# A change to a kernel

A Trainium2 kernel in raw Bass. Each change is traced through the code before it is run; then its result is given, and at the end why.

## The inputs

The reference program's inputs, by name, type and shape:

~~~text
x: float32 [16, 128, 512]
ctx_1024: float32 [16, 128, 256]
fside_BxSx2_0: float32 [16, 128, 2]
L0_attn_W_Q: float32 [16, 512, 128]
L0_attn_b_Q: float32 [16, 128]
L0_attn_W_K: float32 [16, 512, 128]
L0_attn_b_K: float32 [16, 128]
L0_attn_W_V: float32 [16, 512, 128]
L0_attn_b_V: float32 [16, 128]
L0_attn_W_O: float32 [16, 128, 512]
L0_attn_b_O: float32 [512]
L0_xattn_Wq: float32 [512, 512]
L0_xattn_Wkv: float32 [256, 1024]
L0_xattn_Wout: float32 [512, 512]
L0_xattn_bout: float32 [512]
L0_ffn_router_w: float32 [32, 512]
L0_ffn_e_bias: float32 [32]
L0_ffn_W_gate: float32 [32, 512, 256]
L0_ffn_W_up: float32 [32, 512, 256]
L0_ffn_W_down: float32 [32, 256, 512]
L0_ffn_shared_gate: float32 [512, 512]
L0_ffn_shared_up: float32 [512, 512]
L0_ffn_shared_down: float32 [512, 512]
L1_attn_weight_qkv: float32 [1536, 512]
L1_attn_weight_out: float32 [512, 512]
L1_xattn_Wq: float32 [512, 2048]
L1_xattn_Wk: float32 [256, 2048]
L1_xattn_Wv: float32 [256, 2048]
L1_xattn_Wo: float32 [2048, 512]
L1_xattn_gq: float32 [128]
L1_xattn_gk: float32 [128]
L1_ffn_gate_w: float32 [8, 512]
L1_ffn_gate_proj: float32 [8, 352, 512]
L1_ffn_up_proj: float32 [8, 352, 512]
L1_ffn_down_proj: float32 [8, 512, 352]
~~~

## The kernel

This version passes the check below. Parts that the changes do not touch are left out, as marked.

~~~python
from contextlib import ExitStack
import numpy as np
import concourse.bass as bass
from concourse import mybir
from concourse.alu_op_type import AluOpType
F32 = mybir.dt.float32
F32R = mybir.dt.float32r
I32 = mybir.dt.int32
U32 = mybir.dt.uint32
ALU = mybir.AluOpType
ACT = mybir.ActivationFunctionType
AX = mybir.AxisListType
P = 128
D = 512
C = D // P
B = 16
# ... lines 17 to 19 left out
def done(n):
    return n + 1 + LEAD
# ... lines 22 to 25 left out
        self.nc, self.ctx, self.name, self.used = nc, ctx, name, []
# ... lines 27 to 31 left out
    def sbuf(self, name, shape, dt=F32):
        return self.ctx.enter_context(self.nc.sbuf_tensor(f"{self.name}_{name}", shape, dt))
# ... lines 34 to 36 left out
    def sems(self, *names):
        return [self.sem(n) for n in names]
def head_start(engine, *sems):
    for s in sems:
        engine.sem_inc(s, LEAD)
def carry_wait(engine, still):
    engine.memset(still[:], 0.0)
def heads(ap, n):
    return ap.rearrange("p (h d) -> p h d", h=n)
def split_product(nc, ps, a_hi, a_lo, b_hi, b_lo, start=True, stop=True):
    nc.tensor.matmul(ps, a_lo, b_hi, start=start, stop=False)
    nc.tensor.matmul(ps, a_hi, b_lo, start=False, stop=False)
    return nc.tensor.matmul(ps, a_hi, b_hi, start=False, stop=stop)
def wide_attention(nc, name, psum, ident, x_src, x_dst, w_dram, rope=None, rms=None, background=None, keep=None):
    G, H = 4, 4
    KC = C if rope else w_dram["ctxT"].shape[2]
    KINDS = "qkvo"
    QK = "qk" if rope else "kq"
    with ExitStack() as ctx:
        st = Stage(nc, ctx, name)
        pQ, pK, pV, pA, pB, pS, pP, pO = psum
        rows_of = {"q": C, "k": KC, "v": KC, "o": H}
        raw = st.sbuf("raw", [P, 3, C, D])
        RAW = {"q": 0, "k": 1, "v": 2, "o": 0}
        hi = {n: st.sbuf(f"w{n}_hi", [P, rows_of[n], D], F32R) for n in KINDS}
        lo = {n: st.sbuf(f"w{n}_lo", [P, rows_of[n], D], F32R) for n in KINDS}
        xin = st.sbuf("xin", [P, D])
        xall = st.sbuf("xall", [P, B, D])
        x_hi = st.sbuf("x_hi", [P, 2, C, P], F32R)
        x_lo = st.sbuf("x_lo", [P, 2, C, P], F32R)
# ... lines 67 to 72 left out
        qT = st.sbuf("qT", [P, H, P])
        kT = st.sbuf("kT", [P, H, P])
        v = st.sbuf("v", [P, 2, D])
        probT = st.sbuf("probT", [P, H, P])
        z_hi = st.sbuf("z_hi", [P, H, P], F32R)
        z_lo = st.sbuf("z_lo", [P, H, P], F32R)
# ... lines 79 to 84 left out
        nmax = st.sbuf("nmax", [P, H])
        rsum = st.sbuf("rsum", [P, H])
        rinv = st.sbuf("rinv", [P, H])
# ... lines 88 to 112 left out
        pe_x, pe_q, pe_k, pe_v = st.sems("pe_x", "pe_q", "pe_k", "pe_v")
        pe_qt, pe_kt, pe_s, pe_pt, pe_z, pe_o = st.sems("pe_qt", "pe_kt", "pe_s", "pe_pt", "pe_z", "pe_o")
        pe_used = {"q": pe_q, "k": pe_k, "v": pe_v, "o": pe_o}
        act_x, act_qt, act_kt, act_e, act_z, act_pt, act_hi = st.sems(
            "act_x", "act_qt", "act_kt", "act_e", "act_z", "act_pt", "act_hi")
        v_tq, v_tk, v_q, v_k, v_v = st.sems("v_tq", "v_tk", "v_q", "v_k", "v_v")
        v_aq, v_ak, v_sm, v_nm, v_nb, v_zl, v_ri, v_p = st.sems("v_aq", "v_ak", "v_sm", "v_nm", "v_nb", "v_zl", "v_ri", "v_p")
        v_y, v_st, v_mv, v_yn = st.sems("v_y", "v_st", "v_mv", "v_yn")
        g_q, g_k, g_mq, g_mk, g_rq, g_rk, g_x, g_c, g_ve, g_rs, g_lo = st.sems(
            "g_q", "g_k", "g_mq", "g_mk", "g_rq", "g_rk", "g_x", "g_c", "g_ve", "g_rs", "g_lo")
# ... lines 123 to 187 left out
            def store(b):
                if keep is None:
                    sp.wait_ge(v_yn, done(b))
                    sp.dma_start(x_dst[b], yall[:, b, :]).then_inc(out_st, 16)
# ... lines 192 to 228 left out
            def take_z(u):
                act.wait_ge(pe_z, done(u))
                act.wait_ge(pe_o, done(u - 1))
                nc.scalar.copy(z_hi[:], pA[:, :]).then_inc(act_z, 1)
# ... lines 233 to 312 left out
            def residual(b):
                if rope:
                    nc.gpsimd.tensor_tensor(yall[:, b, :], yall[:, b, :], bo[:], ALU.add).then_inc(g_x, 1)
            def norm(b):
                pool.wait_ge(v_mv, done(b))
                nc.gpsimd.tensor_tensor(rstd[:], mv[:, 1:2], eps[:], ALU.add).then_inc(g_ve, 1)
                pool.wait_ge(g_ve, done(b))
                nc.gpsimd.tensor_tensor(rstd[:], rstd[:], mhalf[:, 0:1], ALU.pow).then_inc(g_rs, 1)
# ... lines 321 to 418 left out
            def normed(b):
                dve.wait_ge(g_rs, done(b))
                nc.vector.tensor_scalar(yall[:, b, :], yall[:, b, :], mv[:, 0:1], rstd[:], ALU.subtract, ALU.mult).then_inc(v_yn, 1)
# ... lines 422 to 426 left out
                    nc.vector.tensor_tensor(sm[:], heads(pS[:, :], H), tab["mask"][:].unsqueeze(1).to_broadcast([P, H, P]),
                                            ALU.add).then_inc(v_sm, 1)
# ... lines 429 to 463 left out
        def _(pe):
# ... lines 465 to 473 left out
            def project(n, ps, a_hi, a_lo, g, b, par, sem):
                ready(n, g, b)
                for c in range(rows_of[n]):
                    step = split_product(nc, ps[:, :], a_hi[:, par, c, :], a_lo[:, par, c, :], hi[n][:, c, :], lo[n][:, c, :],
                                         start=c == 0, stop=c == rows_of[n] - 1)
                step.then_inc(sem, 1)
# ... lines 480 to 496 left out
            def probs_v(u, par):
                pe.wait_ge(act_pt, done(u))
                pe.wait_ge(v_v, done(u))
                for j in range(H):
                    step = nc.tensor.matmul(pA[:, P * j:P * j + P], v[:, par, P * j:P * j + P], probT[:, j, :],
                                            start=True, stop=True)
                step.then_inc(pe_z, 1)
            def output(g, b):
# ... lines 505 to 551 left out
            turn_k(0)
            each_unit(pe, slot)
# ... lines 554 to 560 stand in the diff
    W = 32
    NBLK = NH * W // P
    ROUNDS = NBLK // 4
# ... lines 564 to 573 stand in the diff
        hi = {n: st.sbuf(f"w{n}_hi", [P, rows_of[n], D], F32R) for n in KINDS}
        lo = {n: st.sbuf(f"w{n}_lo", [P, rows_of[n], D], F32R) for n in KINDS}
        xin = st.sbuf("xin", [P, D])
        xres = st.sbuf("xres", [P, D])
        x_hi = st.sbuf("x_hi", [P, C, P], F32R)
        x_lo = st.sbuf("x_lo", [P, C, P], F32R)
        qs = st.sbuf("qs", [P, NH, W])
        ks = st.sbuf("ks", [P, NH, W])
# ... lines 582 to 590 stand in the diff
        z_lo = st.sbuf("z_lo", [P, C, P], F32R)
        rinv = st.sbuf("rinv", [P, 2, HB])
# ... lines 593 to 596 left out
        rstd = st.sbuf("rstd", [P, 1])
        mhalf = st.sbuf("mhalf", [P, 1])
# ... lines 599 to 605 stand in the diff
            s_hi = st.sbuf("s_hi", [P, KC, P], F32R)
            s_lo = st.sbuf("s_lo", [P, KC, P], F32R)
# ... lines 608 to 614 left out
            ts = {n: st.sbuf("ts" + n, [P, D]) for n in "qk"}
        else:
            s_hi, s_lo = x_hi, x_lo
# ... lines 618 to 642 stand in the diff
            sp.dma_start(xin[:], x_src(0)).then_inc(x_in, 16)
            if rope:
                sp.dma_start(src[:], w_dram["ctxT"][:, 0]).then_inc(ctx_in, 16)
# ... lines 646 to 648 left out
            def next_tiles(b):
                sp.wait_ge(pe_x, done(b))
                sp.dma_start(xin[:], x_src(b + 1)).then_inc(x_in, 16)
                if rope:
                    sp.wait_ge(g_sl, done(b))
                    sp.dma_start(src[:], w_dram["ctxT"][:, b + 1]).then_inc(ctx_in, 16)
            def store(b):
                if keep is None:
                    sp.wait_ge(v_yn, done(b))
                    sp.dma_start(x_dst(b), yn[:]).then_inc(out_st, 16)
# ... lines 659 to 672 stand in the diff
        def _(act):
            head_start(act, act_x, act_v, act_t, act_e, act_pt, act_zt, act_sh)
# ... lines 675 to 678 left out
            else:
                act.dma_start(mask[:], w_dram["mask"]).then_inc(c_in, 16)
            def take_x(b):
# ... lines 682 to 688 stand in the diff
                    act.wait_ge(pe_v, done(b - 1))
                    nc.scalar.copy(s_hi[:], src[:]).then_inc(act_sh, 1)
            def take_z(b):
                act.wait_ge(pe_zt, done(b))
                act.wait_ge(pe_o, done(b - 1))
                nc.scalar.copy(z_hi[:], pT[:, :]).then_inc(act_zt, 1)
            def split_hi(n):
                act.wait_ge(w_in[n], 16)
# ... lines 697 to 702 stand in the diff
                t, r = (qT, n) if n < ROUNDS else (kT, n - ROUNDS)
                nc.scalar.copy(t[:, par, 4 * r:4 * r + 4, :], pT[:, :]).then_inc(act_t, 1)
# ... lines 705 to 720 stand in the diff
                    if e == "zt" and back:
                        take_z(b - 1)
# ... lines 723 to 733 left out
            split_hi("o")
            take_v(0, 0)
# ... lines 736 to 743 stand in the diff
            head_start(pool, g_q, g_k, g_low, g_x, g_ve, g_rs, g_sl)
            nc.gpsimd.memset(mhalf[:], -0.5).then_inc(g_c, 1)
            nc.gpsimd.memset(va[:], 1.0).then_inc(g_c, 1)
            nc.gpsimd.memset(eps[:], EPS).then_inc(g_c, 1)
            if rope:
                nc.gpsimd.memset(qs[:], 0.0).then_inc(g_c, 1)
# ... lines 750 to 759 stand in the diff
                    nc.gpsimd.tensor_tensor(s_lo[:], src[:], s_hi[:].bitcast(F32), ALU.subtract).then_inc(g_sl, 1)
# ... lines 761 to 763 left out
            def residual(b):
                if rope:
                    pool.wait_ge(r_in, landed(b))
                    nc.gpsimd.tensor_tensor(xres[:], xres[:], bo[:], ALU.add).then_inc(g_x, 1)
            def norm(b):
                pool.wait_ge(v_mv, done(b))
# ... lines 770 to 806 stand in the diff
                    o = heads(ts[t][:], NH)[:, :, 8 * half:8 * half + 8]
                    i = heads(ps[:, :], NH)[:, :, 8 - 8 * half:16 - 8 * half]
                    last = nc.vector.tensor_tensor(o, i, tab[:, 2 - half, b].unsqueeze(1).to_broadcast([P, NH, 8]), ALU.mult)
# ... lines 810 to 816 stand in the diff
                nc.vector.tensor_tensor(z_lo[:], pT[:, :].rearrange("p (c t) -> p c t", c=C), z_hi[:].bitcast(F32),
                                        ALU.subtract).then_inc(v_zl, 1)
# ... lines 819 to 836 stand in the diff
                    dve.wait_ge(g_x, done(b))
# ... lines 838 to 844 left out
                nc.vector.bn_aggr(mv[:], stats[:]).then_inc(v_mv, 1)
            def normed(b):
                dve.wait_ge(g_rs, done(b))
# ... lines 848 to 883 stand in the diff
            dve.wait_ge(c_in, n_const)
            if rope:
# ... lines 886 to 902 left out
                nc.vector.tensor_scalar(ang[:], ang[:], 3.1415925, -3.1415925, ALU.min, ALU.max).then_inc(v_tab, 2)
                dve.wait_ge(act_tab, 2)
                nc.vector.tensor_scalar(tab[:, 2], tab[:, 1], -1.0, None, ALU.mult).then_inc(v_tab, 1)
# ... lines 906 to 946 stand in the diff
                    last = nc.tensor.transpose(pT[:, P * j:P * j + P], flat[:, P * (4 * r + j):P * (4 * r + j + 1)], ident[:])
                last.then_inc(pe_t, 1)
# ... lines 949 to 1044 stand in the diff
    def __call__(self, ins):
        self.n += 1
        ins.then_inc(self.sem, 1)
        self.engine.wait_ge(self.sem, self.n)
def in_turns(engine, slot, rounds, ring):
    slot(0, 0, back=False)
# ... lines 1051 to 1063 left out
        self.nc, self.ident, self.xall, self.w_dram, self.base, self.first = nc, ident, xall, w_dram, base, first
        self.pX, self.pG, self.pU, self.pO = psum[0:4]
# ... lines 1066 to 1069 left out
        self.wg_in, self.wu_in, self.wd_in, self.pe_x, self.pe_g, self.pe_u, self.pe_o = st.sems(
            "wg_in", "wu_in", "wd_in", "pe_x", "pe_g", "pe_u", "pe_o")
        self.act_x, self.act_g, self.v_h, self.v_b = st.sems("act_x", "act_g", "v_h", "v_b")
# ... lines 1073 to 1134 left out
def route(nc, name, psum, tri, ones, logits, w_dram, NE, K, weight, slot_in, slot_out, grouped):
    NG, CAP, DROPPED = 8, 80, 80 * 32
    with ExitStack() as ctx:
        st = Stage(nc, ctx, name)
# ... lines 1139 to 1164 left out
        else:
# ... lines 1166 to 1169 left out
            first = st.sbuf("first", [P, NE + 1])
# ... lines 1171 to 1281 left out
def dispatch(nc, name, xall, rows, packed, K, bound, ready, shared=None):
    with ExitStack() as ctx:
        st = Stage(nc, ctx, name)
# ... lines 1285 to 1316 left out
class CappedWeights:
    NE, F, R = 32, 256, 8
    def __init__(self, st, w_dram):
        self.w_dram = w_dram
# ... lines 1321 to 1330 left out
def capped_experts(nc, psum, ident, packed, result, zero, weights):
    NE, CAP, F, R = weights.NE, 80, weights.F, weights.R
    FC = F // P
    with ExitStack() as ctx:
        st = Stage(nc, ctx, "m")
        pX, pG, pU, pO = psum[0:2], psum[2:4], psum[4:6], psum[6:8]
# ... lines 1337 to 1344 left out
        z_out, pe_x, pe_g, pe_u, pe_o, act_g, act_y, v_x, v_h = st.sems(
            "z_out", "pe_x", "pe_g", "pe_u", "pe_o", "act_g", "act_y", "v_x", "v_h")
# ... lines 1347 to 1353 left out
            def store(i, n):
                sp.wait_ge(act_y, done(R * i + n))
                sp.dma_start(result[0:NE * CAP].rearrange("(e r) d -> e r d", r=CAP)[R * i + n], ye[:, n % 2, :]).then_inc(y_out[n % 2], 16)
# ... lines 1357 to 1379 left out
            def slot(i, n, back=True, ahead=True):
                e = R * i + n
                act.wait_ge(pe_g, done(e))
                act.wait_ge(v_h, done(e - 2))
                nc.scalar.activation(gate[:, n % 2], pG[n % 2][:, 0:FC * CAP].rearrange("p (c t) -> p c t", c=FC),
                                     ACT.Silu).then_inc(act_g, 1)
                if back:
                    take_y(*preceding(i, n, R))
# ... lines 1388 to 1395 left out
            def slot(i, n, back=True, ahead=True):
                e = R * i + n
                if ahead:
                    take_x(*following(i, n, R))
                dve.wait_ge(act_g, done(e))
                dve.wait_ge(pe_u, done(e))
                nc.vector.tensor_tensor(h[:, n % 2], gate[:, n % 2], pU[n % 2][:, 0:FC * CAP].rearrange("p (c t) -> p c t", c=FC),
                                        ALU.mult).then_inc(v_h, 1)
# ... lines 1404 to 1441 left out
def routed_experts(nc, psum, ident, packed, result, expert, w_dram, NP):
    NE, F, R = 8, 352, 4
    FC = 3
    NT = 2 * NP
    rows = [P, P, F - 2 * P]
    with ExitStack() as ctx:
        st = Stage(nc, ctx, "n")
        pX, pH, pG, pU, pO = psum[0], psum[1], psum[2:4], psum[4:6], psum[6:8]
# ... lines 1450 to 1452 left out
        hi = {k: st.sbuf(f"w{k}_hi", shape[k], F32R) for k in "gud"}
        lo = {k: st.sbuf(f"w{k}_lo", shape[k], F32R) for k in "gud"}
        x_hi, x_lo = (st.sbuf(n, [P, 2, C, P], F32R) for n in ("x_hi", "x_lo"))
# ... lines 1456 to 1462 left out
        pe_x, pe_g, pe_u, pe_h, pe_o, act_x, act_g, act_h, v_x, v_y, v_h, v_hl = st.sems(
            "pe_x", "pe_g", "pe_u", "pe_h", "pe_o", "act_x", "act_g", "act_h", "v_x", "v_y", "v_h", "v_hl")
# ... lines 1465 to 1477 left out
            def store(i, n):
                sp.wait_ge(v_y, done(R * i + n))
                sp.dma_start(result.rearrange("(t r) d -> t r d", r=P)[R * i + n], ye[:, n, :]).then_inc(y_out[n], 16)
# ... lines 1481 to 1653 left out
def combine(nc, name, base, result, rows, weight, x_dst, K, shared=None):
    R = 4
    with ExitStack() as ctx:
        st = Stage(nc, ctx, name)
# ... lines 1658 to 1667 left out
        g_c, g_ve, g_rs, v_k, v_acc, v_st, v_mv, v_yn = st.sems("g_c", "g_ve", "g_rs", "v_k", "v_acc", "v_st", "v_mv", "v_yn")
# ... lines 1669 to 1684 left out
            def store(i, n):
                sp.wait_ge(v_yn, done(R * i + n))
                sp.dma_start(x_dst[R * i + n], yn[:, n, :]).then_inc(y_out[n], 16)
# ... lines 1688 to 1706 left out
            def norm(b):
                n = b % R
                pool.wait_ge(v_mv, done(b))
                nc.gpsimd.tensor_tensor(rstd[:, n:n + 1], mv[:, n, 1:2], eps[:], ALU.add).then_inc(g_ve, 1)
                pool.wait_ge(g_ve, done(b))
                nc.gpsimd.tensor_tensor(rstd[:, n:n + 1], rstd[:, n:n + 1], mhalf[:], ALU.pow).then_inc(g_rs, 1)
# ... lines 1713 to 1719 left out
        def _(dve):
# ... lines 1721 to 1737 left out
            def normed(i, n):
                dve.wait_ge(g_rs, done(R * i + n))
                dve.wait_ge(y_out[n], landed(i))
                nc.vector.tensor_scalar(yn[:, n], acc[:, n], mv[:, n, 0:1], rstd[:, n:n + 1], ALU.subtract, ALU.mult).then_inc(v_yn, 1)
# ... lines 1742 to 1769 left out
def logits_only(nc, name, psum, ident, xall, w_dram, logits, NE, prefetch=None):
    R = 4
    with ExitStack() as ctx:
        st = Stage(nc, ctx, name)
        pX, pT, pL = psum[0:2], psum[2:4], psum[4:6]
# ... lines 1775 to 1777 left out
        w_in, pe_x, pe_t, pe_l, act_x, v_t, v_l = st.sems("w_in", "pe_x", "pe_t", "pe_l", "act_x", "v_t", "v_l")
# ... lines 1779 to 1837 left out
def decoder(nc, x, ctxT, c, out):
    def scratch(name, rows):
        return nc.dram_tensor(name, [rows, D], F32, kind="Internal").ap()
    x1, x2, x3 = (scratch(f"x{n}", B * P).rearrange("(b p) d -> b p d", p=P) for n in range(1, 4))
    packed1, result1 = scratch("packed1", 32 * 80), scratch("result1", 32 * 80 + 1)
    packed2, result2 = scratch("packed2", NP2 * 2 * P), scratch("result2", NP2 * 2 * P)
    def of(prefix):
# ... lines 1845 to 1851 stand in the diff
        with nc.Block() as block:
            @block.sync
# ... lines 1854 to 1869 left out
        wide_attention(nc, "a", psum, ident, x, x1, of("a_"), rope=True, background=zero_rows)
# ... lines 1871 to 1878 stand in the diff
            def half(first):
                return lambda st: SharedExpert(nc, st, psum, ident, xall, w, base, first)
            with ExitStack() as routed:
                weights = CappedWeights(Stage(nc, routed, "cw"), w)
                logits_only(nc, "c", psum, ident, xall, w, logits, 32, weights.load_first)
                route(nc, "cr", psum, tri, ones, logits, w, 32, 4, weight, rows, None, True)
                dispatch(nc, "cd", xall, rows, packed1, 4, 32 * 80 - 1, zeroed_rows, half(0))
# ... lines 1886 to 1892 stand in the diff
            wide_attention(nc, "e", psum, ident, x3, None, {**of("e_"), "ctxT": ctxT}, rms=True, keep=xall)
            logits = sc.sbuf("logits", [P, B, 8])
            weight, rows = sc.sbuf("weight", [P, B, 2]), sc.sbuf("rows", [P, B, 2], U32)
# ... lines 1896 to 1902 left out
def rope_tables():
# ... lines 1904 to 1907 left out
    scale = np.float32(1.0 / np.sqrt(128.0))
# ... lines 1909 to 1980 left out
~~~

## The check

Each version is built for the chip and then run in the instruction-level simulator with its race detector on. The run must end, and the outputs must be finite and agree with the reference within bounds. A version can fail by a data race, a semaphore race, a deadlock, NaN or inf, wrong values, a read of memory that it has not written, or a refusal by the build. The simulator fills memory that was never written with NaN and refuses most reads of bytes that still belong to an earlier tile.

## Change 1, to the kernel above

~~~diff
--- before.py
+++ after.py
@@ -554,7 +554,7 @@
             u = G * B - 1
             probs_v(u, 1)
             output(G - 1, B - 1)
-def narrow_attention(nc, name, psum, ident, x_src, x_dst, w_dram, NH, events, rope=False, causal=False, keep=None):
+def narrow_attention(nc, name, banks, ident, x_src, x_dst, w_dram, NH, plan, rope=False, causal=False, keep=None):
     DH = D // NH
     H = 4
     UN = NH // H
@@ -564,10 +564,12 @@
     HB = NH // 2
     KC = C if causal else w_dram["ctxT"].shape[2]
     SCALE = float(1.0 / np.sqrt(float(DH)))
+    LAG = plan["lag"]
     with ExitStack() as ctx:
         st = Stage(nc, ctx, name)
-        pJ, pT, pS0, pS1, pP, pO, pZ0, pZ1 = psum
-        pS, pZ = (pS0, pS1), (pZ0, pZ1)
+        pS = banks[:, 0:2, :]
+        pJ, pT, pP, pO, pZ0, pZ1 = (banks[:, n, :] for n in range(2, 8))
+        pZ = (pZ0, pZ1)
         KINDS = "qkvo"
         rows_of = {"q": C, "k": KC, "v": KC, "o": C}
         raw = {n: st.sbuf(f"w{n}", [P, rows_of[n], D]) for n in KINDS}
@@ -582,9 +584,8 @@
         qT = st.sbuf("qT", [P, 2, NBLK, P])
         kT = st.sbuf("kT", [P, 2, NBLK, P])
         va = st.sbuf("va", [P, 2, NH, DH + 1])
-        nmax = st.sbuf("nmax", [P, 2, H])
-        low = st.sbuf("low", [P, 2, H, P])
-        prob = st.sbuf("prob", [P, 2, H, P])
+        nmax = st.sbuf("nmax", [P, 2, 2 * H])
+        prob = st.sbuf("prob", [P, 2, 2 * H, P])
         probT = st.sbuf("probT", [P, 2, H, P])
         zn = st.sbuf("zn", [P, D])
         z_hi = st.sbuf("z_hi", [P, C, P], F32R)
@@ -599,7 +600,6 @@
         eps = st.sbuf("eps", [P, 1])
         still = st.sbuf("still", [P, 1])
         if causal:
-            sm = st.sbuf("sm", [P, 2, H, P])
             mask = st.sbuf("mask", [P, P])
         if rope:
             src = st.sbuf("ctxT", [P, KC, P])
@@ -618,25 +618,28 @@
         c_in, x_in, r_in, ctx_in, out_st = st.sems("c_in", "x_in", "r_in", "ctx_in", "out_st")
         w_in, w_hi, w_lo = ({n: st.sem(f"{s}_{n}") for n in KINDS} for s in ("in", "hi", "lo"))
         act_sh, g_sl, v_xl, v_zl = st.sems("act_sh", "g_sl", "v_xl", "v_zl")
-        pe_x, pe_q, pe_k, pe_v, pe_t, pe_s, pe_pt, pe_z, pe_zt, pe_o = st.sems(
-            "pe_x", "pe_q", "pe_k", "pe_v", "pe_t", "pe_s", "pe_pt", "pe_z", "pe_zt", "pe_o")
+        pe_x, pe_q, pe_k, pe_v, pe_t, pe_s, pe_pt, pe_z0, pe_z1, pe_zt, pe_o = st.sems(
+            "pe_x", "pe_q", "pe_k", "pe_v", "pe_t", "pe_s", "pe_pt", "pe_z0", "pe_z1", "pe_zt", "pe_o")
         act_x, act_v, act_t, act_e, act_pt, act_zt, act_tab = st.sems("act_x", "act_v", "act_t", "act_e", "act_pt", "act_zt", "act_tab")
-        v_q, v_k, v_sm, v_nm, v_low, v_ri, v_z, v_y, v_st, v_mv, v_yn, v_tab = st.sems(
-            "v_q", "v_k", "v_sm", "v_nm", "v_low", "v_ri", "v_z", "v_y", "v_st", "v_mv", "v_yn", "v_tab")
+        v_q, v_k, v_sm, v_nm, v_low, v_r0, v_r1, v_z0, v_z1, v_y, v_st, v_mv, v_yn, v_tab = st.sems(
+            "v_q", "v_k", "v_sm", "v_nm", "v_low", "v_r0", "v_r1", "v_z0", "v_z1", "v_y", "v_st", "v_mv", "v_yn", "v_tab")
         g_c, g_q, g_k, g_low, g_x, g_ve, g_rs = st.sems("g_c", "g_q", "g_k", "g_low", "g_x", "g_ve", "g_rs")
+        pe_z, v_r, v_z = (pe_z0, pe_z1), (v_r0, v_r1), (v_z0, v_z1)
         q_ready, k_ready = (g_q, g_k) if rope else (v_q, v_k)
         low_ready = g_low if causal else v_low
         n_const = 16 * (3 if rope else 1)
         block = ctx.enter_context(nc.Block())
         def each_batch(engine, slot):
-            for s in range(UN):
-                slot(0, s, 0, back=False)
-            with engine.Fori(0, B // 2 - 1) as i:
-                for par in (1, 0):
+            for b in (0, 1):
+                for s in range(UN):
+                    slot(b, s, b, back=b > 0, older=False)
+            with engine.Fori(0, B // 2 - 2) as i:
+                for par in (0, 1):
                     for s in range(UN):
-                        slot(2 * i + 2 - par, s, par)
-            for s in range(UN):
-                slot(B - 1, s, 1, ahead=False)
+                        slot(2 * i + 2 + par, s, par)
+            for b in (B - 2, B - 1):
+                for s in range(UN):
+                    slot(b, s, b % 2, ahead=b < B - 1)
         @block.sync
         def _(sp):
             sp.sem_inc(out_st, 16)
@@ -659,14 +662,16 @@
             def next_residual(b):
                 sp.wait_ge(v_y, done(b))
                 sp.dma_start(xres[:], x_src(b + 1)).then_inc(r_in, 16)
-            next_tiles(0)
-            with sp.Fori(0, B - 2) as b:
-                next_tiles(b + 1)
+            for b in range(3):
+                next_tiles(b)
+            with sp.Fori(0, B - 4) as b:
+                next_tiles(b + 3)
                 next_residual(b)
                 store(b)
-            next_residual(B - 2)
-            store(B - 2)
-            store(B - 1)
+            for b in range(B - 4, B):
+                if b < B - 1:
+                    next_residual(b)
+                store(b)
             if keep is None:
                 sp.wait_ge(out_st, landed(B))
         @block.scalar
@@ -682,7 +687,7 @@
                 act.wait_ge(pe_x, done(b))
                 if not rope:
                     act.wait_ge(pe_v, done(b - 1))
-                nc.scalar.copy(x_hi[:], pJ[:, :]).then_inc(act_x, 1)
+                nc.scalar.copy(x_hi[:], pT[:, :]).then_inc(act_x, 1)
             def take_context(b):
                 if rope:
                     act.wait_ge(ctx_in, landed(b))
@@ -697,6 +702,7 @@
                 nc.scalar.copy(hi[n][:], raw[n][:]).then_inc(w_hi[n], 1)
             def take_v(b, par):
                 act.wait_ge(pe_v, done(b))
+                act.wait_ge(pe_z1, done(b - 2))
                 nc.scalar.copy(va[:, par, :, 0:DH], heads(pJ[:, :], NH)).then_inc(act_v, 1)
             def take_t(b, par, n):
                 act.wait_ge(pe_t, done(2 * ROUNDS * b + n))
@@ -705,16 +711,19 @@
             def take_prob(u, s):
                 act.wait_ge(pe_pt, done(u))
                 nc.scalar.copy(probT[:, s % 2], pP[:, :]).then_inc(act_pt, 1)
-            def slot(b, s, par, back=True, ahead=True):
+            def exponent(w, p):
+                act.wait_ge(low_ready, done(w))
+                nc.scalar.activation(prob[:, p % 2], prob[:, p % 2], ACT.Exp, scale=SCALE).then_inc(act_e, 1)
+            def slot(b, s, par, back=True, ahead=True, older=True):
                 u = UN * b + s
-                if back or s >= 2:
-                    take_prob(u - 2, s)
-                act.wait_ge(low_ready, done(u))
-                nc.scalar.activation(prob[:, s % 2], low[:, s % 2], ACT.Exp, scale=SCALE).then_inc(act_e, 1)
-                for e in events[s]:
+                if s % 2:
+                    exponent(UN // 2 * b + s // 2, s // 2)
+                if back or s >= LAG:
+                    take_prob(u - LAG, s - LAG)
+                for e in plan["act"][s]:
                     if e == "x" and ahead:
                         take_x(b + 1)
-                    if e == "q" and ahead:
+                    if e == "c" and ahead:
                         take_context(b + 1)
                     if e == "v" and ahead:
                         take_v(b + 1, 1 - par)
@@ -736,8 +745,8 @@
             for n in range(2 * ROUNDS):
                 take_t(0, 0, n)
             each_batch(act, slot)
-            take_prob(UN * B - 2, 0)
-            take_prob(UN * B - 1, 1)
+            for s in range(UN - LAG, UN):
+                take_prob(UN * (B - 1) + s, s)
             take_z(B - 1)
         @block.gpsimd
         def _(pool):
@@ -750,10 +759,11 @@
                 nc.gpsimd.memset(ks[:], 0.0).then_inc(g_c, 1)
             pool.wait_ge(g_c, 5 if rope else 3)
             pool.wait_ge(c_in, n_const)
-            def rotated(b):
-                for t, o, v_sem, g_sem in (("q", qs, v_q, g_q), ("k", ks, v_k, g_k)):
-                    pool.wait_ge(v_sem, done(b))
-                    nc.gpsimd.tensor_tensor(o[:, :, 0:DH], heads(tc[t][:], NH), heads(ts[t][:], NH), ALU.add).then_inc(g_sem, 1)
+            def rotated(b, t):
+                o, v_sem, g_sem = (qs, v_q, g_q) if t == "q" else (ks, v_k, g_k)
+                pool.wait_ge(v_sem, done(b))
+                pool.wait_ge(pe_t, done(2 * ROUNDS * b - 1))
+                nc.gpsimd.tensor_tensor(o[:, :, 0:DH], heads(tc[t][:], NH), heads(ts[t][:], NH), ALU.add).then_inc(g_sem, 1)
             def context_lo(b):
                 if rope:
                     pool.wait_ge(act_sh, done(b))
@@ -770,37 +780,42 @@
                 nc.gpsimd.tensor_tensor(rstd[:], mv[:, 1:2], eps[:], ALU.add).then_inc(g_ve, 1)
                 pool.wait_ge(g_ve, done(b))
                 nc.gpsimd.tensor_tensor(rstd[:], rstd[:], mhalf[:], ALU.pow).then_inc(g_rs, 1)
-            def slot(b, s, par, back=True, ahead=True):
-                u = UN * b + s
-                if causal:
-                    pool.wait_ge(v_nm, done(u))
-                    pool.wait_ge(act_e, done(u - 2))
-                    nc.gpsimd.tensor_tensor(low[:, s % 2], sm[:, s % 2], nmax[:, s % 2].unsqueeze(2).to_broadcast([P, H, P]),
+            def slot(b, s, par, back=True, ahead=True, older=True):
+                if causal and s % 2:
+                    w = UN // 2 * b + s // 2
+                    p = s // 2 % 2
+                    pool.wait_ge(v_nm, done(w))
+                    nc.gpsimd.tensor_tensor(prob[:, p], prob[:, p], nmax[:, p].unsqueeze(2).to_broadcast([P, 2 * H, P]),
                                             ALU.add).then_inc(g_low, 1)
-                for e in events[s]:
-                    if e == "q" and ahead:
+                for e in plan["pool"][s]:
+                    if e == "c" and ahead:
                         context_lo(b + 1)
-                    if e == "k" and ahead and rope:
-                        rotated(b + 1)
-                    if e == "o" and back:
-                        norm(b - 1)
-                        residual(b)
+                    if e in "qk" and ahead and rope:
+                        rotated(b + 1, e)
+                    if e == "n" and older:
+                        norm(b - 2)
+                        residual(b - 1)
             context_lo(0)
             split_lo("v")
             if rope:
-                rotated(0)
+                rotated(0, "q")
+                rotated(0, "k")
             split_lo("o")
             residual(0)
             each_batch(pool, slot)
+            norm(B - 2)
+            residual(B - 1)
             norm(B - 1)
         @block.vector
         def _(dve):
-            head_start(dve, v_q, v_k, v_sm, v_nm, v_low, v_ri, v_z, v_y, v_st, v_mv, v_yn, v_xl, v_zl)
+            head_start(dve, v_q, v_k, v_sm, v_nm, v_low, v_r0, v_r1, v_z0, v_z1, v_y, v_st, v_mv, v_yn, v_xl, v_zl)
             def take(b, ps, t, out, pe_sem, v_sem):
                 dve.wait_ge(pe_sem, done(b))
                 if not rope:
+                    dve.wait_ge(pe_t, done(2 * ROUNDS * b - 1))
                     nc.vector.tensor_copy(out[:].rearrange("p h w -> p (h w)"), ps[:, :]).then_inc(v_sem, 1)
                     return
+                dve.wait_ge(g_q if t == "q" else g_k, done(b - 1))
                 nc.vector.tensor_tensor(tc[t][:].rearrange("p (n f) -> p n f", f=8), ps[:, :].rearrange("p (n f) -> p n f", f=8),
                                         tab[:, 0, b].unsqueeze(1).to_broadcast([P, 2 * NH, 8]), ALU.mult)
                 for half in range(2):
@@ -810,7 +825,7 @@
                 last.then_inc(v_sem, 1)
             def take_x_lo(b):
                 dve.wait_ge(act_x, done(b))
-                nc.vector.tensor_tensor(x_lo[:], pJ[:, :].rearrange("p (c t) -> p c t", c=C), x_hi[:].bitcast(F32),
+                nc.vector.tensor_tensor(x_lo[:], pT[:, :].rearrange("p (c t) -> p c t", c=C), x_hi[:].bitcast(F32),
                                         ALU.subtract).then_inc(v_xl, 1)
             def take_z_lo(b):
                 dve.wait_ge(act_zt, done(b))
@@ -819,18 +834,14 @@
             def split_lo(n):
                 dve.wait_ge(w_hi[n], 1)
                 nc.vector.tensor_tensor(lo[n][:], raw[n][:], hi[n][:].bitcast(F32), ALU.subtract).then_inc(w_lo[n], 1)
-            def take_z(b):
-                dve.wait_ge(pe_z, done(UN * b + UN - 1))
-                for n in range(2):
-                    z = pZ[n][:, 0:HB * (DH + 1)].rearrange("p (h d) -> p h d", h=HB)
-                    last = nc.vector.reciprocal(rinv[:, n], z[:, :, DH])
-                last.then_inc(v_ri, 1)
-                dve.wait_ge(v_ri, done(b))
-                for n in range(2):
-                    z = pZ[n][:, 0:HB * (DH + 1)].rearrange("p (h d) -> p h d", h=HB)
-                    last = nc.vector.tensor_tensor(heads(zn[:, n * D // 2:(n + 1) * D // 2], HB), z[:, :, 0:DH],
-                                                   rinv[:, n].unsqueeze(2).to_broadcast([P, HB, DH]), ALU.mult)
-                last.then_inc(v_z, 1)
+            def take_z(b, n):
+                dve.wait_ge(pe_z[n], done(b))
+                dve.wait_ge(pe_zt, done(b - 1))
+                z = pZ[n][:, 0:HB * (DH + 1)].rearrange("p (h d) -> p h d", h=HB)
+                nc.vector.reciprocal(rinv[:, n], z[:, :, DH]).then_inc(v_r[n], 1)
+                dve.wait_ge(v_r[n], done(b))
+                nc.vector.tensor_tensor(heads(zn[:, n * D // 2:(n + 1) * D // 2], HB), z[:, :, 0:DH],
+                                        rinv[:, n].unsqueeze(2).to_broadcast([P, HB, DH]), ALU.mult).then_inc(v_z[n], 1)
             def norm(b):
                 dve.wait_ge(pe_o, done(b))
                 if rope:
@@ -848,36 +859,42 @@
                 if keep is None:
                     dve.wait_ge(out_st, landed(b))
                 nc.vector.tensor_scalar(yn[:] if keep is None else keep[:, b, :], y[:], mv[:, 0:1], rstd[:], ALU.subtract, ALU.mult).then_inc(v_yn, 1)
-            def slot(b, s, par, back=True, ahead=True):
+            def lower(w, u, p):
+                scores = pS.rearrange("p n (h k) -> p (n h) k", h=H)
+                nb = nmax[:, p].unsqueeze(2).to_broadcast([P, 2 * H, P])
+                dve.wait_ge(pe_s, done(w))
+                if causal:
+                    dve.wait_ge(pe_pt, done(u - 3))
+                    nc.vector.tensor_tensor(prob[:, p], scores, mask[:].unsqueeze(1).to_broadcast([P, 2 * H, P]),
+                                            ALU.add).then_inc(v_sm, 1)
+                    dve.wait_ge(v_sm, done(w))
+                    nc.vector.tensor_reduce(nmax[:, p], prob[:, p], AX.X, ALU.max, negate=True).then_inc(v_nm, 1)
+                else:
+                    nc.vector.tensor_reduce(nmax[:, p], scores, AX.X, ALU.max, negate=True).then_inc(v_nm, 1)
+                    dve.wait_ge(v_nm, done(w))
+                    dve.wait_ge(pe_pt, done(u - 3))
+                    nc.vector.tensor_tensor(prob[:, p], scores, nb, ALU.add).then_inc(v_low, 1)
+            def slot(b, s, par, back=True, ahead=True, older=True):
                 u = UN * b + s
-                dve.wait_ge(pe_s, done(u))
-                nb = nmax[:, s % 2].unsqueeze(2).to_broadcast([P, H, P])
-                if causal:
-                    dve.wait_ge(g_low, done(u - 2))
-                    nc.vector.tensor_tensor(sm[:, s % 2], heads(pS[s % 2][:, :], H), mask[:].unsqueeze(1).to_broadcast([P, H, P]),
-                                            ALU.add).then_inc(v_sm, 1)
-                    dve.wait_ge(v_sm, done(u))
-                    nc.vector.tensor_reduce(nmax[:, s % 2], sm[:, s % 2], AX.X, ALU.max, negate=True).then_inc(v_nm, 1)
-                else:
-                    nc.vector.tensor_reduce(nmax[:, s % 2], heads(pS[s % 2][:, :], H), AX.X, ALU.max, negate=True).then_inc(v_nm, 1)
-                    dve.wait_ge(v_nm, done(u))
-                    dve.wait_ge(act_e, done(u - 2))
-                    nc.vector.tensor_tensor(low[:, s % 2], heads(pS[s % 2][:, :], H), nb, ALU.add).then_inc(v_low, 1)
-                if s == 2 and back:
-                    take_z(b - 1)
-                for e in events[s]:
+                for e in plan["dve"][s]:
+                    if e == "s":
+                        lower(UN // 2 * b + s // 2, u, s // 2 % 2)
                     if e == "x" and ahead:
                         take_x_lo(b + 1)
+                    if e == "z0" and back:
+                        take_z(b - 1, 0)
+                    if e == "z1" and back:
+                        take_z(b - 1, 1)
                     if e == "zt" and back:
                         take_z_lo(b - 1)
                     if e == "q" and ahead:
                         take(b + 1, pJ, "q", qs, pe_q, v_q)
                     if e == "k" and ahead:
-                        take(b + 1, pJ, "k", ks, pe_k, v_k)
-                    if e == "o" and back:
-                        norm(b - 1)
-                    if e == "n" and back:
-                        normed(b - 1)
+                        take(b + 1, pO, "k", ks, pe_k, v_k)
+                    if e == "y" and older:
+                        norm(b - 2)
+                    if e == "n" and older:
+                        normed(b - 2)
             take_x_lo(0)
             split_lo("q")
             split_lo("k")
@@ -906,41 +923,53 @@
                 dve.wait_ge(v_tab, 9)
                 dve.wait_ge(g_c, 5)
             take(0, pJ, "q", qs, pe_q, v_q)
-            take(0, pJ, "k", ks, pe_k, v_k)
+            take(0, pO, "k", ks, pe_k, v_k)
             each_batch(dve, slot)
-            take_z(B - 1)
+            norm(B - 2)
+            take_z(B - 1, 0)
+            normed(B - 2)
+            take_z(B - 1, 1)
             take_z_lo(B - 1)
             norm(B - 1)
             normed(B - 1)
         @block.tensor
         def _(pe):
-            head_start(pe, pe_x, pe_q, pe_k, pe_v, pe_t, pe_s, pe_pt, pe_z, pe_zt, pe_o)
+            head_start(pe, pe_x, pe_q, pe_k, pe_v, pe_t, pe_s, pe_pt, pe_z0, pe_z1, pe_zt, pe_o)
             def turn_x(b):
                 pe.wait_ge(x_in, landed(b))
-                pe.wait_ge(act_v, done(b - 1))
+                pe.wait_ge(act_t, done(2 * ROUNDS * b - 1))
                 for c in range(C):
-                    last = nc.tensor.transpose(pJ[:, P * c:P * c + P], xin[:, P * c:P * c + P], ident[:])
+                    last = nc.tensor.transpose(pT[:, P * c:P * c + P], xin[:, P * c:P * c + P], ident[:])
                 last.then_inc(pe_x, 1)
-            def project(n, ps, a_hi, a_lo, sem):
-                for c in range(rows_of[n]):
-                    last = split_product(nc, ps[:, :], a_hi[:, c, :], a_lo[:, c, :], hi[n][:, c, :], lo[n][:, c, :],
-                                         start=c == 0, stop=c == rows_of[n] - 1)
-                last.then_inc(sem, 1)
-            def project_q(b):
-                pe.wait_ge(v_xl, done(b))
-                project("q", pJ, x_hi, x_lo, pe_q)
-            def project_k(b):
-                if rope:
-                    pe.wait_ge(g_sl, done(b))
-                pe.wait_ge(v_q, done(b))
-                project("k", pJ, s_hi, s_lo, pe_k)
-            def project_v(b):
-                pe.wait_ge(v_k, done(b))
-                project("v", pJ, s_hi, s_lo, pe_v)
+            def project(n, ps, a_hi, a_lo, sem, parts):
+                first, behind = parts
+                for i in range(first, behind):
+                    c, k = divmod(i, 3)
+                    a = (a_lo, a_hi, a_hi)[k][:, c, :]
+                    w = (hi[n], lo[n], hi[n])[k][:, c, :]
+                    last = nc.tensor.matmul(ps[:, :], a, w, start=i == 0, stop=i == 3 * rows_of[n] - 1)
+                if behind == 3 * rows_of[n]:
+                    last.then_inc(sem, 1)
+            def project_q(b, parts):
+                if parts[0] == 0:
+                    pe.wait_ge(v_xl, done(b))
+                    pe.wait_ge(act_v, done(b - 1))
+                project("q", pJ, x_hi, x_lo, pe_q, parts)
+            def project_k(b, parts):
+                if parts[0] == 0:
+                    if rope:
+                        pe.wait_ge(g_sl, done(b))
+                    pe.wait_ge(v_y, done(b - 3))
+                project("k", pO, s_hi, s_lo, pe_k, parts)
+            def project_v(b, parts):
+                if parts[0] == 0:
+                    pe.wait_ge(v_q, done(b))
+                project("v", pJ, s_hi, s_lo, pe_v, parts)
             def turn(b, n):
                 src, r = (qs, n) if n < ROUNDS else (ks, n - ROUNDS)
                 pe.wait_ge(q_ready if n < ROUNDS else k_ready, done(b))
                 pe.wait_ge(act_t, done(2 * ROUNDS * b + n - 1))
+                pe.wait_ge(v_xl, done(b))
                 pe.wait_ge(v_zl, done(b - 2))
                 flat = src[:].rearrange("p h w -> p (h w)")
                 for j in range(4):
@@ -949,96 +978,128 @@
             def place(s, j):
                 r, block_ = s % 4, 4 * (s // 4) + j
                 return 4 * block_ + r, slice(W * r, W * r + W), block_
+            def scores(w, s, par):
+                pe.wait_ge(v_sm if causal else v_low, done(w - 1))
+                for j in range(H):
+                    for n in range(2):
+                        _, rows, blk = place(s + n, j)
+                        last = nc.tensor.matmul(pS[:, n, P * j:P * j + P], qT[rows, par, blk, :], kT[rows, par, blk, :],
+                                                start=True, stop=True)
+                last.then_inc(pe_s, 1)
             def turn_prob(u, s):
-                pe.wait_ge(act_e, done(u))
+                if s % 2 == 0:
+                    pe.wait_ge(act_e, done((u - s) // 2 + s // 2))
                 pe.wait_ge(act_pt, done(u - 1))
                 for j in range(H):
-                    last = nc.tensor.transpose(pP[:, P * j:P * j + P], prob[:, s % 2, j, :], ident[:])
+                    last = nc.tensor.transpose(pP[:, P * j:P * j + P], prob[:, s // 2 % 2, H * (s % 2) + j, :], ident[:])
                 last.then_inc(pe_pt, 1)
             def probs_v(u, b, s, par):
                 pe.wait_ge(act_pt, done(u))
                 if s == 0:
                     pe.wait_ge(act_v, done(b))
-                    pe.wait_ge(v_z, done(b - 1))
+                if s in (0, UN // 2):
+                    pe.wait_ge(v_z[2 * s // UN], done(b - 1))
                 for j in range(H):
                     h = place(s, j)[0]
                     col = (h % HB) * (DH + 1)
                     last = nc.tensor.matmul(pZ[h // HB][:, col:col + DH + 1], probT[:, s % 2, j, :], va[:, par, h, :],
                                             start=True, stop=True)
-                last.then_inc(pe_z, 1)
-            def turn_z(b):
-                pe.wait_ge(v_z, done(b))
-                pe.wait_ge(act_t, done(2 * ROUNDS * (b + 1) + 2 * ROUNDS - 1))
+                if s in (UN // 2 - 1, UN - 1):
+                    last.then_inc(pe_z[2 * s // UN], 1)
+            def turn_z(b, ahead=True):
+                for n in range(2):
+                    pe.wait_ge(v_z[n], done(b))
+                pe.wait_ge(v_xl, done(b + 2 if ahead else B - 1))
+                pe.wait_ge(act_t, done(2 * ROUNDS * min(b + 2, B) - 1 if isinstance(b, int) else 2 * ROUNDS * (b + 2) - 1))
                 for c in range(C):
                     last = nc.tensor.transpose(pT[:, P * c:P * c + P], zn[:, P * c:P * c + P], ident[:])
                 last.then_inc(pe_zt, 1)
-            def output(b):
-                pe.wait_ge(v_zl, done(b))
-                pe.wait_ge(v_y, done(b - 1))
-                project("o", pO, z_hi, z_lo, pe_o)
-            def slot(b, s, par, back=True, ahead=True):
+            def output(b, parts, ahead=True):
+                if parts[0] == 0:
+                    pe.wait_ge(v_zl, done(b))
+                    pe.wait_ge(v_y, done(b - 1))
+                    pe.wait_ge(v_k, done(b + 2 if ahead else B - 1))
+                project("o", pO, z_hi, z_lo, pe_o, parts)
+            def slot(b, s, par, back=True, ahead=True, older=True):
                 u = UN * b + s
-                early = "zt" not in events[s]
-                if s == 0:
-                    pe.wait_ge(act_t, done(2 * ROUNDS * b + 2 * ROUNDS - 1))
-                pe.wait_ge(v_sm if causal else v_low, done(u - 2))
-                for j in range(H):
-                    _, rows, blk = place(s, j)
-                    last = nc.tensor.matmul(pS[s % 2][:, P * j:P * j + P], qT[rows, par, blk, :], kT[rows, par, blk, :],
-                                            start=True, stop=True)
-                last.then_inc(pe_s, 1)
-                if early:
-                    for e in events[s]:
-                        if isinstance(e, int) and ahead:
-                            turn(b + 1, e)
-                if back or s >= 2:
-                    turn_prob(u - 2, s)
-                if back or s >= 3:
-                    s3 = (s - 3) % UN
-                    here = s >= 3
-                    probs_v(u - 3, b if here else b - 1, s3, par if here else 1 - par)
-                for e in events[s]:
+                for e in plan["pe"][s]:
+                    what, *parts = e if isinstance(e, tuple) else (e,)
+                    if what == "s":
+                        if s == 0:
+                            pe.wait_ge(act_t, done(2 * ROUNDS * b + 2 * ROUNDS - 1))
+                        scores(UN // 2 * b + s // 2, s, par)
+                    if what == "p" and (back or s >= LAG):
+                        turn_prob(u - LAG, (s - LAG) % UN)
+                    if what == "pv" and (back or s >= LAG + 1):
+                        s1 = (s - LAG - 1) % UN
+                        here = s >= LAG + 1
+                        probs_v(u - LAG - 1, b if here else b - 1, s1, par if here else 1 - par)
                     if ahead:
-                        if e == "x":
+                        if what == "x":
                             turn_x(b + 1)
-                        if e == "q":
-                            project_q(b + 1)
-                        if e == "k":
-                            project_k(b + 1)
-                        if e == "v":
-                            project_v(b + 1)
-                        if isinstance(e, int) and not early:
-                            turn(b + 1, e)
-                    if back:
-                        if e == "zt":
-                            turn_z(b - 1)
-                        if e == "o":
-                            output(b - 1)
+                        if what == "q":
+                            project_q(b + 1, parts)
+                        if what == "k":
+                            project_k(b + 1, parts)
+                        if what == "v":
+                            project_v(b + 1, parts)
+                        if isinstance(what, int):
+                            turn(b + 1, what)
+                    if back and what == "zt":
+                        turn_z(b - 1, ahead)
+                    if back and what == "o":
+                        output(b - 1, parts, ahead)
+                    if older and what == "o2":
+                        output(b - 2, parts)
             turn_x(0)
             pe.wait_ge(w_lo["q"], 1)
-            project_q(0)
+            project_q(0, (0, 3 * rows_of["q"]))
             pe.wait_ge(w_lo["k"], 1)
-            project_k(0)
+            project_k(0, (0, 3 * rows_of["k"]))
             pe.wait_ge(w_lo["v"], 1)
             pe.wait_ge(g_c, 3)
-            project_v(0)
+            project_v(0, (0, 3 * rows_of["v"]))
             for n in range(2 * ROUNDS):
                 turn(0, n)
             pe.wait_ge(w_lo["o"], 1)
             each_batch(pe, slot)
-            last_u = UN * B - 1
-            turn_prob(last_u - 1, 0)
-            probs_v(last_u - 2, B - 1, UN - 3, 1)
-            turn_prob(last_u, 1)
-            probs_v(last_u - 1, B - 1, UN - 2, 1)
-            probs_v(last_u, B - 1, UN - 1, 1)
-            pe.wait_ge(v_z, done(B - 1))
-            for c in range(C):
-                last = nc.tensor.transpose(pT[:, P * c:P * c + P], zn[:, P * c:P * c + P], ident[:])
-            last.then_inc(pe_zt, 1)
-            output(B - 1)
-EVENTS_8 = [["x"], [], ["q"], ["zt", "k", 0], [1], [2, "o"], [3, "n", "v"], []]
-EVENTS_4 = [[], [], ["x"], ["q", "zt", "k", 0, "o", 1, "n", "v"]]
+            for e in plan["pe"][0]:
+                if isinstance(e, tuple) and e[0] == "o2":
+                    output(B - 2, e[1:], False)
+            for s in range(UN - LAG, UN):
+                probs_v(UN * (B - 1) + s - 1, B - 1, s - 1, 1)
+                turn_prob(UN * (B - 1) + s, s)
+            probs_v(UN * B - 1, B - 1, UN - 1, 1)
+            turn_z(B - 1, False)
+            output(B - 1, (0, 3 * C), False)
+PLAN_8 = {
+    "lag": 3,
+    "pe": [
+        ["s", "p", ("o2", 8, 12), "pv", "x"],
+        ["p", ("q", 0, 3), "pv"],
+        ["s", "p", ("q", 3, 9), "pv"],
+        ["p", ("q", 9, 12), "pv", ("k", 0, 3)],
+        ["s", "p", ("k", 3, 6), "pv", "zt"],
+        ["p", ("v", 0, 3), "pv", ("v", 3, 6), 0],
+        ["s", "p", 1, "pv", ("o", 0, 4), 2],
+        ["p", "pv", 3, ("o", 4, 8)],
+    ],
+    "dve": [["s", "x", "z0"], ["y"], ["s", "n"], ["q"], ["z1", "s", "k"], ["zt"], ["s"], []],
+    "act": [["x", "c"], [], [], [], [], ["zt", "v", 0], [1, 2], [3]],
+    "pool": [["c"], [], ["n"], ["q"], [], ["k"], [], []],
+}
+PLAN_4 = {
+    "lag": 2,
+    "pe": [
+        ["s", "p", ("o2", 0, 6), "x", "pv", ("o2", 6, 12)],
+        ["p", ("q", 0, 6), "pv", ("q", 6, 12)],
+        ["s", "p", ("k", 0, 6), "pv", 0, ("k", 6, 12)],
+        ["p", "zt", ("v", 0, 6), "pv", 1, ("v", 6, 12)],
+    ],
+    "dve": [["s", "x", "z0"], ["y"], ["s", "q", "n", "z1"], ["k", "zt"]],
+    "act": [["x"], [], [0], ["zt", 1, "v"]],
+    "pool": [[], [], ["n"], []],
+}
 class Chain:
     def __init__(self, engine, sem):
         self.engine, self.sem, self.n = engine, sem, 0
@@ -1845,7 +1906,8 @@
         return {n[2:]: a for n, a in c.items() if n.startswith(prefix)}
     with ExitStack() as ctx:
         st = Stage(nc, ctx, "all")
-        psum = [ctx.enter_context(nc.psum_tensor(f"bank{n}", [P, 512], F32)) for n in range(8)]
+        banks = ctx.enter_context(nc.psum_tensor("bank", [P, 8, 512], F32))
+        psum = [banks[:, n, :] for n in range(8)]
         ident, tri, ones = (st.sbuf(n, [P, P]) for n in ("ident", "tri", "ones"))
         zero = st.sbuf("zero", [P, D])
         c_in, packed_out, g_z = st.sems("c_in", "packed_out", "g_z")
@@ -1871,8 +1933,8 @@
         with ExitStack() as moe:
             sc = Stage(nc, moe, "moe1")
             xall = sc.sbuf("xall", [P, B, D])
-            narrow_attention(nc, "b", psum, ident, lambda b: x1[b], None, {**of("b_"), "ctxT": ctxT}, 32,
-                             EVENTS_8, rope=True, keep=xall)
+            narrow_attention(nc, "b", banks, ident, lambda b: x1[b], None, {**of("b_"), "ctxT": ctxT}, 32,
+                             PLAN_8, rope=True, keep=xall)
             base, logits = sc.sbuf("base", [P, B, D]), sc.sbuf("logits", [P, B, 32])
             weight, rows = sc.sbuf("weight", [P, B, 4]), sc.sbuf("rows", [P, B, 4], U32)
             w = of("c_")
@@ -1886,7 +1948,7 @@
                 capped_experts(nc, psum, ident, packed1.rearrange("(e r) d -> e r d", r=80), result1, zero, weights)
             combine(nc, "cc", base, result1, rows, weight, x2, 4, half(8))
         steps = [t.rearrange("l (j n) d -> j l n d", n=8) for t in (x2, x3)]
-        narrow_attention(nc, "d", psum, ident, lambda b: steps[0][b], lambda b: steps[1][b], of("d_"), 16, EVENTS_4, causal=True)
+        narrow_attention(nc, "d", banks, ident, lambda b: steps[0][b], lambda b: steps[1][b], of("d_"), 16, PLAN_4, causal=True)
         with ExitStack() as moe:
             sc = Stage(nc, moe, "moe2")
             xall = sc.sbuf("xall", [P, B, D])
~~~

### Trace

1. The hunks in order.
- Signature: `psum, events` become `banks, plan`.
- `LAG`, and banks remapped: pS 0-1, pJ 2, pT 3, pP 4, pO 5, pZ0 6, pZ1 7.
- `low` and `sm` go; `nmax` and `prob` widen to 2*H.
- `pe_z`, `v_ri`, `v_z` split into two semaphores each; `each_batch` peels two batches at each end.
- SP runs `next_tiles` three batches ahead of `next_residual` and `store`.
- ACT: x is copied from pT, `take_v` waits on `pe_z1`, and the exponent covers pairs.
- Pool: `rotated` runs per tensor; the add is in place on `prob`.
- DVE: `take_z(b, n)` per half, `lower` per pair, k taken from pO.
- PE: projections in parts, `scores` per pair, new `turn_z` and `output` waits; plans replace events.
- Decoder: one `[P, 8, 512]` PSUM tensor; calls with NH=32/PLAN_8 and NH=16/PLAN_4.

2. Shapes and space. PSUM is 8 x 512 x 4 = 16 KiB per partition, exactly eight banks. In SBUF, `prob` grows by 4 KiB while `low` frees 4 KiB, and in the causal case `sm` frees 4 KiB more. `pS.rearrange("p n (h k) -> p (n h) k", h=H)` has steps 512 and 128 with h=4, so (n h) merges evenly. Each matmul still writes 128 columns of one bank. The two row groups of a pair go to two different banks (n=0 and n=1), so no two row tiles meet in one bank within a pair. The next pair waits for `v_low` or `v_sm`.

3. Pairs in `prob`. `lower` at an even u overwrites half p, last used by units u-4 and u-3. `dve.wait_ge(pe_pt, done(u - 3))` covers both transposes. For LAG 3, `turn_prob(u-3)` is issued in PE slot u, after "s"; for LAG 2 it is issued in slot u-1. Neither forms a cycle. `turn_prob` reads `H * (s % 2) + j`, which matches the (n h) order. This closes.

4. PLAN_8, bank pO. In batch b, k(b+1) starts in slot 3 after "o2" finishes in slot 0, and waits `v_y` for b-2. `output(b-1)` starts in slot 6 and waits `v_k` for b+1. The output's third part follows in slot 0, before any new k. No two groups are open in pO together.

5. PLAN_8, bank pT. Order: x in slot 0, zt in slot 4, turn 0 in slot 5, then 1, 2, 3. `turn_z(b-1)` waits `act_t` to `2*ROUNDS*(b+1)-1`, which is every turn issued before it, and `v_xl` of b+1. Turn 0 of b+1 waits `v_zl` of b-1. The ACT queue has zt and v before its first take_t (the 0 in slot 5), and DVE has zt in slot 5. The order is consistent.

6. PLAN_8, banks pZ. NH=32, UN=8, HB=16. `place(s, j)` gives block 4*(s//4)+j and h = 4*block + s%4. For s=0..3, h is 0..15, all in pZ0; for s=4..7, 16..31, all in pZ1. The increments at s=3 (2*3//8=0) and s=7 (14//8=1) then mark whole halves, and the waits at s=0 and s=4 guard them. For this plan the split is sound.

7. Does the same split hold for PLAN_4? NH=16, UN=4, HB=8. `r, block_ = s % 4, 4 * (s // 4) + j` gives block j for every s, so h = 4*j + s.
- s=0: heads 0, 4, 8, 12. s=1: 1, 5, 9, 13. s=2: 2, 6, 10, 14. s=3: 3, 7, 11, 15.
- `pZ[h // HB]` sends j=0,1 to pZ0 and j=2,3 to pZ1. Every unit therefore writes both banks.
- `if s in (UN // 2 - 1, UN - 1): last.then_inc(pe_z[2 * s // UN], 1)`: s=1 increments `pe_z0`, s=3 increments `pe_z1`.
So `pe_z0` counts a batch as done when pZ0 holds only heads 0, 1, 4, 5; heads 2, 3, 6, 7 are still to come.

8. Does anything else hold DVE back? Batch 1, slot 0, LAG=2: PE "pv" has s=0 < 3, so s1 = (0-3)%4 = 1, that is `probs_v` of unit 1 of batch 0, which raises `pe_z0`. Unit 2 follows in slot 1, unit 3 in slot 2. DVE slot 0 is `["s", "x", "z0"]`: `take_z(0, 0)` waits `pe_z[0]` at done(0) and `pe_zt` at done(-1), then `nc.vector.reciprocal(rinv[:, n], z[:, :, DH])` reads all eight heads of pZ0. `lower` before it waits on `pe_s`, issued at the start of PE slot 0, and on `pe_pt` at done(1), the transpose of unit 1; `take_x_lo` waits on `act_x`. None of these needs unit 2's product. On the PE side, unit 2 waits `act_pt`, and, since s=2 is UN//2, `v_z[1]` at done(-1). It never waits `v_z[0]` of batch 0. The matmuls into heads 2 and 6 of pZ0 and the DVE read of those columns are thus unordered in both directions. The Trainium skill's PSUM page also makes a PE write and a VectorE read of one bank and quadrant at once a collision.

9. The reverse side fails too. `probs_v` for s=0 of batch b waits only `v_z[0]` of b-1, yet writes heads 8 and 12 into pZ1. It is issued in slot 3 after "zt", and `turn_z(b-1)` waits both `v_z`, so here PE queue order happens to close it. The fault is the early `pe_z0`.

10. Bank pT under PLAN_4. PE issues turn 0 of b+1 in slot 2, then "zt" in slot 3. With ROUNDS=1, `turn_z(b-1)` waits `act_t` at done(2*(b+1)-1) = done(2b+1), the last turn of batch b. Turn 0 of b+1 is index 2b+2, so its ACT copy out of pT is not waited for. Could the "p" before "zt" order it? It waits `act_pt` at done(u-1), with u = 4b+1, a copy that ACT issues in slot 2 ahead of its 0 event. `v_z` and `v_xl` do not involve that copy either. A second unordered pair: PE writes pT while ACT may read it.

11. Could something stop the run earlier? In stage d, PE "o2" in slot 0 needs `v_zl` of b-2, given in DVE slot 3 of b-1; "y" in slot 1 follows it; k in slot 2 needs `v_y` of b-2. No cycle. SP's `next_tiles(b + 3)` waits `pe_x` from batch b+2 slot 0, and `v_y(b)` comes in slot 1 of the same batch, so SP does not block. The value of `LEAD` and lines 17 to 19 are left out.

12. Weighing. Stage b looks ordered in what is printed. Stage d has two pairs of accesses with no ordering, on pZ0 and on pT; the pZ0 one recurs every batch and would also give stale heads. With the race detector on, the unordered access should be reported before the output comparison. The forecast is a data race in the 16-head stage.

Verdict before the run: it fails with a data race (chance of passing: 4 in 100).

### Result

The version failed with a data race.

~~~text
PsumBankConflict: PSUM bank conflict (core 0): PE WRITE(bank) and the earlier DVE READ(bank) both use PSUM bank 6, partitions 0-31, and nothing orders them: the earlier instruction is DVE instruction #1719 and engine PE is only synchronized with DVE instructions through #1717.
Prior Instruction I-10776 : DVE TensorTensor wait:S[d_v_r0]>=5 out=[dt.float32@d_zn_set:[[512, 128], [1, 256]]] in=[dt.float32@bank_set+3072:[[4096, 128], [33, 8], [1, 32]], dt.float32@d_rinv_set:[[16, 128], [1, 8], [0, 32]]] op=AluOpType.mult  update:S[d_v_z0]++1
Current Instruction I-11267 :  PE Matmult wait:S[d_v_z1]>=4 out=[dt.float32@bank_set+3138:[[4096, 128], [1, 33]]] in=[dt.float32@d_va_set+66:[[1056, 128], [1, 33]], dt.float32@d_probT_set:[[1024, 128], [1, 128]]] start_tensor_calc=True stop_tensor_calc=True tile_size=(128, 128) tile_position=(0, 0) 
~~~

## Trying a fix

Steps 7 and 8 found this: bank 6 is pZ0, prior I-10776 is `take_z(0, 0)`'s multiply, and current I-11267 writes column 66, head 2, waiting only for `d_v_z1`. Both halves need unit 3's `pe_z1`. Step 10's PLAN_4 slip, turn 0 ahead of "zt", is mended too.

~~~diff
--- before.py
+++ after.py
@@ -836,5 +836,5 @@
                 nc.vector.tensor_tensor(lo[n][:], raw[n][:], hi[n][:].bitcast(F32), ALU.subtract).then_inc(w_lo[n], 1)
             def take_z(b, n):
-                dve.wait_ge(pe_z[n], done(b))
+                dve.wait_ge(pe_z[n if UN > H else 1], done(b))
                 dve.wait_ge(pe_zt, done(b - 1))
                 z = pZ[n][:, 0:HB * (DH + 1)].rearrange("p (h d) -> p h d", h=HB)
@@ -1094,9 +1094,9 @@
         ["s", "p", ("o2", 0, 6), "x", "pv", ("o2", 6, 12)],
         ["p", ("q", 0, 6), "pv", ("q", 6, 12)],
-        ["s", "p", ("k", 0, 6), "pv", 0, ("k", 6, 12)],
-        ["p", "zt", ("v", 0, 6), "pv", 1, ("v", 6, 12)],
+        ["s", "p", ("k", 0, 6), "pv", ("k", 6, 12)],
+        ["p", "zt", ("v", 0, 6), 0, "pv", 1, ("v", 6, 12)],
     ],
-    "dve": [["s", "x", "z0"], ["y"], ["s", "q", "n", "z1"], ["k", "zt"]],
-    "act": [["x"], [], [0], ["zt", 1, "v"]],
+    "dve": [["s", "x"], ["y"], ["s", "q", "n", "z0", "z1"], ["k", "zt"]],
+    "act": [["x"], [], [], ["zt", 0, 1, "v"]],
     "pool": [[], [], ["n"], []],
 }
~~~

Both reads now follow unit 3. Left in DVE slot 0, z0 would deadlock: PE's k in slot 2 waits for `v_y` from DVE slot 1. Turn 0 of b+1 waits for `v_zl` of b-1, which needs the later "zt", so its old place would deadlock as well; after "zt" that wait is met. Unit 0 of the next batch follows `turn_z`'s two `v_z` waits. The main risk is a further fault in stage d or a left-out line. Chance of passing: 84 in 100.

The patched version passed the check.

The run confirms that the patched version passes; it was not run on a chip. The patch cures the fault, and its wait in `take_z` adds no order beyond what `place` calls for at UN=4. Turn 0 moves for another reason, its wait for `v_zl`. It gives up, in PLAN_4, the early read of pZ0 in slot 0 and turn 0 in slot 2. Raising `pe_z0` after unit 3 was another place to mend. No run tested the "zt" hunks or the move of z0 alone; that each is needed rests on the printed waits.

## Why change 1 failed

The deciding rule comes from the message and from the Trainium skill's PSUM page: two engines on one bank and quadrant must be ordered. Before the change, `take_z` waited for the batch's last unit, so the spread of heads over both banks did no harm. By that page an overlap on a chip raises PSUM_COLLISION and corrupts reads; an early read also takes heads 2, 3, 6, 7 before they are written.

The trace in hindsight. The forecast was right. Steps 7 and 8 decided it.

Step 11, "No cycle", is false: in batch 1 slot 2, `turn(2, 0)` waits for `v_zl` at done(0), which needs `pe_zt` of batch 0, which PE issues only in slot 3. That is a deadlock. The run did not reach it: unit 2 of batch 0 comes a slot earlier, in slot 1.

Step 10, "PE writes pT while ACT may read it", is false as a reachable race: from batch 1 on, turn 0 of b+1 blocks on that same `v_zl`, so the "zt" behind it is never issued. The missing `act_t` wait itself is real. Step 12 counts this pair as a second one and says that the pZ0 pair "recurs every batch"; both are false, since PE would stop in batch 1 slot 2. The patched version has neither fault, since turn 0 now follows "zt".

Step 9, "The reverse side fails too", is false: its own `turn_z` order closes it.

To carry over. When one completion semaphore is split per bank, list which units write each bank for every head count the code is called with. When a plan reorders PE work, check that no wait needs a result issued later on the same queue.
